# A change to a kernel

A Trainium2 kernel in raw Bass. Each change is traced through the code before it is run; then its result is given, and at the end why.

## The inputs

From the reference program:

~~~python
kernel_name = 'mk_macaron_d1_jaxref_r8_d6a8ef'
~~~

The reference program's inputs, by name, type and shape:

~~~text
L0_attn_x: float32 [8, 512, 128]
L0_attn_w_qkv: float32 [128, 384]
L0_attn_w_out: float32 [128, 128]
L0_attn_b_out: float32 [128]
L0_attn_gamma: float32 [128]
L0_attn_beta: float32 [128]
L0_ffn_ln_gamma: float32 [128]
L0_ffn_ln_beta: float32 [128]
L0_ffn_fc1_q: int32 [128, 512]
L0_ffn_fc1_scales: float32 [1, 512]
L0_ffn_fc1_bias: float32 [512]
L0_ffn_fc2_q: int32 [512, 128]
L0_ffn_fc2_scales: float32 [4, 128]
L0_ffn_fc2_bias: float32 [128]
~~~

## The kernel

This version passes the check below. Parts that the changes do not touch are left out, as marked.

~~~python
from contextlib import ExitStack
import concourse.bass as bass
from concourse import mybir
F32 = mybir.dt.float32
F32R = mybir.dt.float32r
I32 = mybir.dt.int32
ACT = mybir.ActivationFunctionType
ALU = mybir.AluOpType
P = 128
B, S, D = 8, 512, 128
H, HD = 16, 8
F = 512
TT = S // P
FT = F // P
HG = 4
NG = H // HG
NP, PH = NG // 2, 2 * HG
STEPS = NG * TT
ROW = P // HG
SLOTS = ROW // HD
QK_SCALES = (HD ** -0.5, 1.0)
VW = P // HG
HW = VW // 2
QB = S // VW
LN_EPS = 1e-5
KERN_EPS = 1e-6
ZERO_POINT = 128.0
FIRST_FILLS = ["hT", "fc1.0", "fc1.1", "fc1.2", "fc1.3", "fc2", "uT", "v", "k", "q"]
PRE_FILLS = ["hT", "fc1.0", "fc1.1", "fc1.2", "fc1.3", "fc2", "uT", "k", "q", "v"]
BESIDE = ["load_x", "xr", "x1_beta", "u_bias"]
POST_FILLS = ["hT", "fc1.0", "fc1.1", "fc1.2", "fc1.3", "fc2"]
FIRST_PARTS = [("k0", 0), ("q0", 0), ("q0", 1), ("k0", 1)]
PE_FIRST = [
    "warm_up.8", "weights.b1", "first.hT.0", "first.fc1.0.0", "first.fc1.1.0", "first.hT.1", "first.low.0.0",
    "first.fc1.2.0", "first.fc1.3.0", "first.low.1.0", "first.low.2.0", "first.low.3.0",
    "first.fc1.0.1", "first.low.0.1", "first.fc1.1.1", "first.low.1.1", "first.fc1.2.1", "first.low.2.1",
    "first.fc1.3.1", "first.low.3.1", "first.fc2.0.0",
    "first.fc2.0.1", "first.fc2.1.0", "first.fc2.2.0", "first.fc2.3.0", "first.fc2.1.1", "first.fc2.2.1",
    "first.fc2.3.1", "warm_up.7", "first.uT.0", "first.k0.0", "first.uT.1", "first.q0.0", "first.q0.1", "first.v.0",
    "first.k0.1"
]
PE_START = [
    (["first.v.1", "first.k.1"], []),
    (["first.q.1"], ["pre.hT@1"]),
    ([], []),
    (["pre.fc1.0@1"], []),
    (["pre.fc1.1@1"], []),
    (["pre.fc1.2@1"], []),
    (["pre.fc1.3@1"], []),
    (["pre.fc2.0@1"], ["pre.fc2.1@1"]),
    (["pre.fc2.2@1", "pre.fc2.3@1"], []),
    ([], []),
    ([], []),
    ([], ["pre.uT@1"]),
    ([], ["pre.k@1"]),
    ([], ["pre.q@1"]),
    ([], ["pre.v@1"]),
    (["pre.hT@2"], []),
]
PE_ORDER = [
# ... lines 61 to 72 left out
    ([], ["pre.k@1", "post.fc1.1@-1"]),
    ([], ["pre.q@1", "post.fc1.2@-1"]),
    ([], ["pre.v@1"]),
    (["post.fc1.3@-1", "pre.hT@2"], []),
]
BARE_STEPS = (3, 4, 5, 6, 7, 8, 10)
PE_LAST = ([], [
    "post.fc2.0@-2", "post.fc2.1@-2", "post.fc2.2@-2", "last.op.0@-1", "last.op.1@-1", "post.fc2.3@-2", "warm_up.23@-1",
    "last.hT.0@-1", "last.fc1.0.0@-1", "last.fc1.1.0@-1", "last.fc1.2.0@-1", "last.hT.1@-1", "last.fc1.3.0@-1",
    "last.low.0.0@-1", "last.low.1.0@-1", "last.low.2.0@-1", "last.low.3.0@-1", "last.fc1.0.1@-1", "last.fc1.1.1@-1",
    "last.low.0.1@-1", "last.fc1.2.1@-1", "last.low.1.1@-1", "last.fc1.3.1@-1", "last.low.2.1@-1", "last.low.3.1@-1",
    "last.fc2.0.0@-1", "last.fc2.0.1@-1", "last.fc2.1.0@-1", "last.fc2.2.0@-1", "last.fc2.1.1@-1", "last.fc2.3.0@-1",
    "last.fc2.2.1@-1", "last.fc2.3.1@-1"
])
ACT_FIRST = [
    "weights.w1_hi", "first.hT.0", "first.hT.1", "first.fc1.0.1", "first.fc1.1.1",
    "first.fc1.2.1", "first.fc1.3.1", "first.uT.0", "first.t_u.0", "first.uT.1", "first.k0.0", "first.q0.0",
    "first.t_u.1", "first.q0.1", "first.v.0", "first.k0.1"
]
ACT_START = [
    ["first.v.1", "first.k.1"],
    ["first.q.1"],
    ["pre.hT@1", "pre.load_x@2"],
    ["pre.fc1.0@1"],
    ["pre.fc1.1@1"],
    ["pre.fc1.2@1"],
    ["pre.fc1.3@1"],
    [],
    [],
    [],
    [],
    ["pre.uT@1"],
    ["pre.k@1"],
    ["pre.q@1"],
# ... lines 107 to 109 left out
ACT_ORDER = [
# ... lines 111 to 127 left out
ACT_LAST = [
# ... lines 129 to 131 left out
DVE_FIRST = [
    "weights.slots", "first.x_stats.0", "first.x_stats.1", "weights.w1", "first.x_apply.0", "weights.w1_lo",
    "first.x_apply.1", "first.hT.0", "weights.b1", "first.hT.1", "weights.w2", "weights.w_qkv", "first.xr.1",
    "pre.x_stats@1", "first.x1.0", "first.x1_stats.0", "first.x1.1", "first.x1_stats.1", "first.u_apply.0",
    "first.u_apply.1", "first.uT.0", "first.uT.1", "first.k0.0", "first.q0.0", "first.q0.1", "first.k0.1"
]
DVE_START = [
    ["first.k_lo.1"],
    ["first.q_lo.1"],
    ["pre.hT@1"],
    [],
    ["pre.x_stats@2"],
    [],
    [],
    [],
    ["pre.x1@1"],
    ["pre.x1_stats@1"],
    [],
    [],
    ["oT.0", "den.0", "pre.k_lo@1"],
    ["pre.q_lo@1"],
    ["a.0"],
    ["pre.hT@2"],
]
DVE_ORDER = [
# ... lines 157 to 173 left out
DVE_LAST = [
# ... lines 175 to 179 left out
POOL_FIRST = [
# ... lines 181 to 183 left out
POOL_START = [
# ... lines 185 to 187 left out
POOL_ORDER = [
# ... lines 189 to 204 left out
]
POOL_LAST = [
    "last.y_stats.0@-1", "last.y_stats.1@-1", "last.x2_stats.0@-1", "last.x2_stats.1@-1", "last.mix@-1"
]
def heads_of(g):
    return slice(PH * (g // 2) + g % 2, PH * (g // 2 + 1), 2)
def tasks(b, names):
    for entry in names:
        name, _, offset = entry.partition("@")
        stage, _, what = name.partition(".")
        batch = b + int(offset or 0)
        if 0 <= batch < B and ((stage, batch) not in (("pre", 0), ("post", B - 1)) or what in BESIDE):
            yield stage, what, batch
def build(nc, x, w_qk, w_v, w_out, fc1_q, fc2_q, fc2_scales, columns, lines, out):
    x_rows = x.rearrange("b (p t) d -> b p t d", t=TT)
    out_rows = out.rearrange("b (p t) d -> b p t d", t=TT)
    with ExitStack() as ctx:
        def sb(name, shape, dtype=F32):
            return ctx.enter_context(nc.sbuf_tensor(name, shape, dtype))
        def psum(name, shape):
            return ctx.enter_context(nc.psum_tensor(name, shape, F32))
        def sem(name):
            return ctx.enter_context(nc.semaphore(name))
# ... lines 228 to 233 left out
        wqk_hi, wqk_lo = sb("wqk_hi", [P, 4, D], F32R), sb("wqk_lo", [P, 4, D], F32R)
# ... lines 235 to 257 left out
            def x(self, b):
                return self.two_x[b % len(self.two_x)]
            def n(self, fill):
                return self.fills.index(fill) + 1
            def n_at_edge(self, fill):
                return (FIRST_FILLS if self.fills is PRE_FILLS else self.fills).index(fill) + 1
# ... lines 264 to 277 left out
        pre, post = Stage("pre", PRE_FILLS, 2), Stage("post", POST_FILLS, 1)
        norm_x, norm_x1 = Norm("norm_x", True), Norm("norm_x1", False)
        norm_y, norm_x2 = Norm("norm_y", False), Norm("norm_x2", True)
        def cols_of(h):
            return slice(S // 2 * h, S // 2 * (h + 1))
        def tiles_of(h):
            return range(TT // 2 * h, TT // 2 * (h + 1))
        def rows_in(h):
            return slice(TT // 2 * h, TT // 2 * (h + 1))
        def half_bank(st, h):
            return ((pre, post) if st is pre else (post, pre))[h].bank
        def turn_bank(st, h):
            return half_bank(pre, h) if st is pre else (pre.bank, o_bank[0])[h]
        def of_half(first, whole, h, b):
            return (first, 1) if h == 0 else (whole, b + 1)
        def filled(st, h, fill):
            n = st.n_at_edge(fill)
            return (st.full_a, n) if h == 0 else (st.full, len(st.fills) * (0 if st is pre else B - 1) + n)
        def emptied(st, h, fill):
            if st is post and fill.startswith("fc1"):
                return last_silu, int(fill[-1]) + 1
            if st is post and h == 1:
                return last_free, ("hT", "fc2").index(fill) + 1
            if h == 1 or fill.startswith("fc1"):
                return st.free, len(st.fills) * (0 if st is pre else B - 1) + st.n_at_edge(fill)
            return st.free_a, st.n_at_edge(fill) - (FT if fill != "hT" else 0)
        def free_before(st, b, fill):
            return len(st.fills) * b + st.n(fill) - 1
        def first_bank(i, h):
            return scores[1][:, h, cols_of(h)] if i == 0 else (scores[0][:, 0, :], o_bank[0])[h][:, cols_of(h)]
        def first_high(i):
            return (post.t_hi, post.t_lo)[i]
        def copied(g, b):
            return 64 * (b + 1 if g > 0 else b)
# ... lines 312 to 314 left out
        qk_parts = [sb("q_parts", [P, 2, S], F32R), sb("k_parts", [P, 2, S], F32R)]
# ... lines 316 to 318 left out
        probs = sb("probs", [P, 2, HG, S])
# ... lines 320 to 326 left out
        scores = [psum(f"scores{i}", [P, 2, S]) for i in range(2)]
# ... lines 328 to 334 left out
        w1_ready, w2_ready, wqkv_ready = sem("w1_ready"), sem("w2_ready"), sem("wqkv_ready")
        ident_ready, ident_zero, warm_ready, v_ready = sem("ident_ready"), sem("ident_zero"), sem("warm_ready"), sem("v_ready")
        x_loaded = [sem(f"x_loaded{i}") for i in range(2)]
        high_in = [sem("q_high_in"), sem("k_high_in")]
        qk_in = [sem(f"qk_in{g}") for g in range(NG)]
        slots_link, slots_ready = sem("slots_link"), sem("slots_ready")
        first_made, first_high_in, first_in = sem("first_made"), sem("first_high_in"), sem("first_in")
        v_in, v_in_a = sem("v_in"), sem("v_in_first_half")
        u_rows, u_rows_by_t, u_hi_in, u_lo_in = (sem("u_rows"), sem("u_rows_by_t"), sem("u_hi_in"),
                                                  sem("u_lo_in"))
        last_silu, last_free = sem("last_silu"), sem("last_bank_free_second_half")
        u_hi_a, u_lo_a, x_loaded_a = sem("u_hi_first_half"), sem("u_lo_first_half"), sem("x_loaded_first_half")
        op_a, y_a, y_link_a, x2_a = (sem("op_first_half"), sem("y_first_half"), sem("y_link_first_half"),
                                     sem("x2_first_half"))
        scores_done = [sem(f"scores_done{i}") for i in range(2)]
        probs_done = [sem(f"probs_done{i}") for i in range(2)]
        pv_done = sem("pv_done")
        o_read, a_done, aT_in = sem("o_read"), sem("a_done"), sem("aT_in")
        op_done, y_done = sem("op_done"), sem("y_done")
        norm_link = sem("norm_link")
        x1_beta_in, u_bias_in = sem("x1_beta_in"), sem("u_bias_in")
        y_link, yn_in, yg_in, x2_done = sem("y_link"), sem("yn_in"), sem("yg_in"), sem("x2_done")
        out_stored = sem("out_stored")
        block = ctx.enter_context(nc.Block())
        def rows_to(op, g, first):
            return op[first::2, g, :].bitcast(F32)
        def rows_of(i, parts, g):
            return qk_parts[i][ROW * g:ROW * (g + 1), parts, :].bitcast(F32)
# ... lines 363 to 398 left out
        def _(pe):
            mm, transpose = nc.tensor.matmul, nc.tensor.transpose
            def next_fill(st, b, fill):
                if free_before(st, b, fill) > 0:
                    pe.wait_ge(st.free, free_before(st, b, fill))
            def warm_up(n):
                for _ in range(n):
                    mm(o_bank[1][:, 0:P], ident[:, :], ident[:, :], start=True, stop=True)
            def keep_warm(n):
                pe.wait_ge(pre.free, len(PRE_FILLS) * B)
                for _ in range(n):
                    mm(pre.bank[:, 0:P], ident[:, :], ident[:, :], start=True, stop=True)
            def transposes(st, b, rows, done):
                pe.wait_ge(done, b + 1)
                for t in range(TT):
                    last = transpose(st.bank[:, P * t:P * (t + 1)], rows[:, t, :], ident[:, :])
                last.then_inc(st.full, 1)
            def by_tokens(into, tokens, t, w, start, stop):
                for j in range(HG):
                    part = slice(P * t + VW * j, P * t + VW * (j + 1))
                    last = mm(into[VW * j:VW * (j + 1), P * t:P * (t + 1)], tokens[:, part], w, start=start, stop=stop)
                return last
            def two_products(into, w_hi, w_lo, t_hi):
                mm(into, w_hi, t_hi, start=True, stop=False)
                mm(into, w_lo, t_hi, start=False, stop=False)
            def ffn(st, b, what):
# ... lines 425 to 438 left out
                elif what.startswith("fc2"):
                    f = int(what[-1])
                    if f == 0:
                        next_fill(st, b, "fc2")
                    pe.wait_ge(st.free, len(st.fills) * b + st.n(f"fc1.{f}"))
                    for t in range(TT):
                        last = by_tokens(st.bank, st.y[:, f, :], t, w2[:, f, :], f == 0 and t == 0, f == FT - 1 and t == TT - 1)
                    if f == FT - 1:
                        last.then_inc(st.full, 1)
            def step_scores(b, s):
                g, kt = divmod(s, TT)
# ... lines 450 to 452 left out
                    pe.wait_ge(first_in, 4)
                if kt == 0 and copied(g, b) > 0:
                    pe.wait_ge(qk_in[g], copied(g, b))
                for j in range(2):
                    for i in range(2):
                        if STEPS * b + s > 0:
                            pe.wait_ge(probs_done[i], 2 * STEPS * b + 2 * s - 1 + j)
                        rows = slice(ROW * (2 * i + j), ROW * (2 * i + j + 1))
                        mm(scores[i][:, j, :], k_op[rows, g, P * kt:P * (kt + 1)], q_op[rows, g, :],
                           start=True, stop=True).then_inc(scores_done[i], 1)
            def step_values(b, s):
                g, kt = divmod(s, TT)
                pair, odd = divmod(g, 2)
# ... lines 466 to 471 left out
                        pe.wait_ge(first_in, 4)
                    if g == 2 and b == 0:
                        pe.wait_ge(*emptied(pre, 1, "k"))
                    if not odd and NP * b + pair - 1 > 0:
                        pe.wait_ge(o_read, NP * b + pair - 1)
                for i in range(2):
                    pe.wait_ge(probs_done[i], 2 * STEPS * b + 2 * s + 2)
                for j in range(HG):
                    last = mm(o_bank[pair][VW * j:VW * (j + 1), :], v_op[:, kt, heads_of(g).start + 2 * j, :],
                              probs[:, s % 2, j, :], start=(odd == 0 and kt == 0), stop=(odd == 1 and kt == TT - 1))
                last.then_inc(pv_done, 1)
            def task(stage, what, b):
                if stage == "pre":
# ... lines 485 to 488 left out
                    elif what in ("q", "k"):
# ... lines 490 to 493 left out
                        pe.wait_ge(u_lo_in, b + 1)
                        mm(pre.bank[:, :], wqk_hi[:, i, :], pre.t_lo[:, :], start=False, stop=True).then_inc(pre.full, 1)
                    elif what == "v":
                        pe.wait_ge(pre.free, per * b + pre.n("uT"))
                        next_fill(pre, b, "v")
                        for t in range(TT):
# ... lines 500 to 515 left out
            def edge(st, b, what, h):
                cols, into = cols_of(h), half_bank(st, h)
                done = st.full if h else st.full_a
                if what in ("hT", "uT"):
# ... lines 520 to 524 left out
                    for t in tiles_of(h):
# ... lines 526 to 529 left out
                        last = transpose(turn_bank(st, h)[:, P * t:P * (t + 1)], rows[:, t, :], ident[:, :])
                    last.then_inc(done, 1)
                elif what.startswith("fc1"):
                    f = int(what[-1])
                    weights, to = slice(P * f, P * (f + 1)), scores[f // 2][:, f % 2, cols]
                    pe.wait_ge(*of_half(st.t_hi_a, st.t_hi_in, h, b))
                    if st is pre:
                        pe.wait_ge(w1_ready, 1)
                    else:
                        for i in range(2):
                            pe.wait_ge(probs_done[i], 2 * STEPS * B)
                    two_products(to, w1_hi[:, weights], w1_lo[:, weights], st.t_hi[:, cols])
                elif what.startswith("low"):
                    f = int(what[-1])
                    weights, to = slice(P * f, P * (f + 1)), scores[f // 2][:, f % 2, cols]
                    pe.wait_ge(*emptied(st, h, "hT"))
                    mm(to, w1_hi[:, weights], st.t_lo[:, cols], start=False, stop=True).then_inc(done, 1)
                elif what.startswith("fc2"):
                    f = int(what[-1])
# ... lines 549 to 551 left out
                    if st is post and f == 0 and h == 0:
                        pe.wait_ge(post.free, len(post.fills) * b)
                    elif st is post and f == 0:
                        pe.wait_ge(*emptied(post, 0, "hT"))
# ... lines 556 to 558 left out
                    if f == FT - 1:
                        last.then_inc(done, 1)
                elif what in ("q0", "k0"):
                    i = "qk".index(what[0])
                    pe.wait_ge(wqkv_ready, 1)
                    pe.wait_ge(*emptied(pre, 1, "fc1.3"))
                    pe.wait_ge(b1_ready, 1)
                    pe.wait_ge(*of_half(u_hi_a, u_hi_in, h, b))
                    two_products(first_bank(i, h), wqk_hi[:, 2 + i, :], wqk_lo[:, 2 + i, :], pre.t_hi[:, cols])
                    pe.wait_ge(*of_half(u_lo_a, u_lo_in, h, b))
                    mm(first_bank(i, h), wqk_hi[:, 2 + i, :], pre.t_lo[:, cols], start=False, stop=True).then_inc(first_made, 1)
                elif what in ("q", "k"):
                    i = "qk".index(what)
                    to = all_heads[i][:, :]
                    if what == "q":
                        pe.wait_ge(*emptied(pre, 1, "v"))
                    two_products(to, wqk_hi[:, i, :], wqk_lo[:, i, :], pre.t_hi[:, :])
                    mm(to, wqk_hi[:, i, :], pre.t_lo[:, :], start=False, stop=True).then_inc(done, 1)
                elif what == "v":
                    pe.wait_ge(wv_loaded, 16)
                    pe.wait_ge(*emptied(pre, h, "uT"))
                    for t in tiles_of(h):
                        last = by_tokens(into, t_u, t, wv[:, :], True, True)
                    last.then_inc(done, 1)
                elif what == "op":
                    pe.wait_ge(wo_loaded, 16)
                    pe.wait_ge(aT_in, b + 1)
                    if h == 0:
                        pe.wait_ge(pre.free, len(PRE_FILLS) * B)
                    for t in tiles_of(h):
                        last = by_tokens((pre.bank, o_bank[0])[h], aT, t, wo[:, :], True, True)
                    last.then_inc(op_done if h else op_a, 1)
            def bias_of_beta():
                pe.wait_ge(cols_loaded, 16)
                pe.wait_ge(w_link, 1)
                for f in range(FT):
                    last = mm(o_bank[0][:, f:f + 1], w1[:, P * f:P * (f + 1)], be_col, start=True, stop=True)
                last.then_inc(b1_added, 1)
            def work(b, names):
                for stage, what, tb in tasks(b, names):
                    if stage == "warm_up":
                        warm_up(int(what))
                    elif what == "b1":
                        bias_of_beta()
                    elif stage in ("first", "last"):
                        edge(pre if stage == "first" else post, tb, what[:-2], int(what[-1]))
                    else:
                        task(stage, what, tb)
# ... lines 607 to 624 left out
        def _(act):
            activation = nc.scalar.activation
            act.dma_start(pre.x(0)[:, rows_in(0), :], x_rows[0][:, rows_in(0), :]).then_inc(x_loaded_a, 16)
            act.dma_start(col_consts[:, :], columns.rearrange("(p n) -> p n", p=P)).then_inc(cols_loaded, 16)
            act.dma_start(rows4[:, :, :], lines.unsqueeze(0).to_broadcast([P, 4, D])).then_inc(rows_loaded, 16)
            def ffn(st, b, what):
                per = len(st.fills)
                if what == "hT":
                    act.wait_ge(st.full, per * b + st.n("hT"))
                    activation(st.t_hi[:, :], st.bank[:, :], ACT.Copy).then_inc(st.t_hi_in, 1)
                elif what.startswith("fc1"):
                    f = int(what[-1])
                    act.wait_ge(st.full, per * b + st.n(what))
                    activation(st.y[:, f, :], st.bank[:, :], ACT.Silu, bias=b1_sum[:, f:f + 1],
                               scale=s1_col[:, f:f + 1]).then_inc(st.free, 1)
            def task(stage, what, b):
                if stage == "pre":
                    per = len(PRE_FILLS)
                    if what == "uT":
                        act.wait_ge(pre.full, per * b + pre.n("uT"))
                        activation(pre.t_hi[:, :], pre.bank[:, :], ACT.Copy).then_inc(u_hi_in, 1)
                        activation(t_u[:, :], pre.bank[:, :], ACT.Copy).then_inc(pre.free, 1)
                    elif what in ("q", "k"):
                        i = "qk".index(what)
                        if what == "k" and b > 0:
                            for g in range(NG):
                                if copied(g, b - 1) > 0:
                                    act.wait_ge(qk_in[g], copied(g, b - 1))
                        act.wait_ge(pre.full, per * b + pre.n(what))
                        activation(qk_parts[i][:, 0, :], pre.bank[:, :], ACT.Copy, scale=QK_SCALES[i]).then_inc(high_in[i], 1)
                    elif what == "v":
                        if b > 0:
# ... lines 657 to 679 left out
            def edge(st, b, what, h):
# ... lines 681 to 685 left out
                elif what.startswith("fc1"):
# ... lines 687 to 690 left out
                    activation(st.y[:, f, :], scores[f // 2][:, f % 2, :], ACT.Silu, bias=b1_sum[:, f:f + 1],
                               scale=s1_col[:, f:f + 1]).then_inc(done, 1)
                elif what == "uT":
                    act.wait_ge(*filled(pre, h, "uT"))
                    activation(pre.t_hi[:, cols], into[:, cols], ACT.Copy).then_inc(u_hi_in if h else u_hi_a, 1)
                elif what == "t_u":
                    act.wait_ge(*of_half(u_lo_a, u_lo_in, h, b))
                    activation(t_u[:, cols], into[:, cols], ACT.Copy).then_inc(done, 1)
                elif what in ("q0", "k0"):
                    i = "qk".index(what[0])
                    act.wait_ge(slots_ready, 2)
                    act.wait_ge(first_made, FIRST_PARTS.index((what, h)) + 1)
                    activation(first_high(i)[:, cols], first_bank(i, h), ACT.Copy, scale=sign_slot[:, i:i + 1]
                               ).then_inc(first_high_in, 1)
                elif what in ("q", "k"):
                    i = "qk".index(what)
                    act.wait_ge(*filled(pre, 1, what))
                    activation(qk_parts[i][:, 0, :], all_heads[i][:, :], ACT.Copy, scale=QK_SCALES[i]).then_inc(high_in[i], 1)
                elif what == "v":
                    act.wait_ge(*filled(pre, h, "v"))
                    activation(v_rows[:, rows_in(h), :], into[:, cols].rearrange("p (t d) -> p t d", d=D), ACT.Copy
                               ).then_inc(done, 1)
                elif what == "store":
                    act.wait_ge(*emptied(post, h, "fc2"))
                    act.dma_start(out_rows[b][:, rows_in(h), :], o_rows[:, rows_in(h), :]).then_inc(out_stored, 16)
            def prepare_w1_hi():
                act.wait_ge(w_link, 1)
                act.wait_ge(cols_loaded, 16)
                activation(w1_hi[:, :], w1[:, :], ACT.Copy, scale=g_col).then_inc(w_link, 1)
            def work(b, names):
                for stage, what, tb in tasks(b, names):
                    if stage == "weights":
                        prepare_w1_hi()
                    elif stage in ("first", "last"):
                        edge(pre if stage == "first" else post, tb, what[:-2], int(what[-1]))
                    else:
                        task(stage, what, tb)
            act.wait_ge(warm_ready, 1)
            activation(warm[:, 1:2], warm[:, 0:1], ACT.Silu)
            work(0, ACT_FIRST)
            for b in range(B):
                for s, beside in enumerate(ACT_ORDER if b > 0 else ACT_START):
                    if STEPS * b + s - 1 > 0:
                        act.wait_ge(pv_done, STEPS * b + s - 1)
                    for j in range(2):
                        act.wait_ge(scores_done[0], 2 * STEPS * b + 2 * s + j + 1)
                        activation(probs[:, s % 2, j, :], scores[0][:, j, :], ACT.Relu).then_inc(probs_done[0], 1)
                    work(b, beside)
            work(B, ACT_LAST)
            act.wait_ge(out_stored, 16 * (B + 1))
        @block.vector
        def _(dve):
            v = nc.vector
            def prepare_slots():
                dve.wait_ge(ident_ready, 1)
                by_slot = ident[:, :].rearrange("p (r c) -> p r c", c=SLOTS)
                v.tensor_reduce(low_slot[:, 0:1], by_slot[:, :, 1::2], mybir.AxisListType.XY, ALU.add)
                v.tensor_reduce(low_slot[:, 1:2], by_slot[:, :, 2:4], mybir.AxisListType.XY, ALU.add).then_inc(slots_link, 1)
                dve.wait_ge(slots_link, 1)
                for i in range(2):
                    v.tensor_scalar(sign_slot[:, i:i + 1], low_slot[:, i:i + 1], 2.0 * QK_SCALES[i], -QK_SCALES[i],
                                    ALU.mult, ALU.add).then_inc(slots_ready, 1)
                dve.wait_ge(slots_ready, 2)
                v.tensor_scalar(low_slot[:, 0:1], low_slot[:, 0:1], QK_SCALES[0], None, ALU.mult
                                ).then_inc(slots_ready, 1)
            def prepare_w1():
                dve.wait_ge(w1_loaded, 16)
                v.tensor_scalar(w1[:, :], w1_int[:, :], -ZERO_POINT, None, ALU.add).then_inc(w_link, 1)
            def prepare_w1_lo():
                dve.wait_ge(w_link, 2)
                v.scalar_tensor_tensor(w1_lo[:, :], w1[:, :], g_col, w1_hi[:, :].bitcast(F32),
                                       ALU.mult, ALU.subtract).then_inc(w1_ready, 1)
            def prepare_b1():
                dve.wait_ge(b1_added, 1)
                dve.wait_ge(cols_loaded, 16)
                v.tensor_tensor(b1_sum[:, :], o_bank[0][:, 0:FT], s1_col, ALU.mult).then_inc(b1_link, 1)
                dve.wait_ge(b1_link, 1)
                v.tensor_tensor(b1_sum[:, :], b1_sum[:, :], b1_col, ALU.add).then_inc(b1_ready, 1)
            def prepare_w2():
                dve.wait_ge(w2_loaded, 32)
                v.tensor_scalar(w2[:, :, :], w2_int[:, :, :], 0.25, -0.25 * ZERO_POINT, ALU.mult, ALU.add).then_inc(w2_link, 1)
                dve.wait_ge(w2_link, 1)
                v.tensor_tensor(w2[:, :, :], w2[:, :, :], s2_rows[:, :, :], ALU.mult).then_inc(w2_ready, 1)
            def prepare_qkv():
                dve.wait_ge(wqkv_loaded, 16)
                v.tensor_copy(wqk_hi[:, :, :], wqk[:, :, :]).then_inc(wqk_link, 1)
                dve.wait_ge(wqk_link, 1)
                v.tensor_tensor(wqk_lo[:, :, :], wqk[:, :, :], wqk_hi[:, :, :].bitcast(F32), ALU.subtract
                                ).then_inc(wqkv_ready, 1)
            def row_stats(norm, b, rows):
                for t in range(TT):
                    last = v.bn_stats(norm.stats[:, t, :], rows[:, t, :])
                last.then_inc(norm.counted, 1)
                dve.wait_ge(norm.counted, b + 1)
                if b > 0:
                    dve.wait_ge(norm.shift_in, b)
                    if norm.twice:
                        dve.wait_ge(norm.mix_in, 2 * b)
                for t in range(TT):
                    last = v.bn_aggr(norm.mv[:, t, :], norm.stats[:, t, :])
                last.then_inc(norm.measured, 1)
            def low_t(st, hi_in, count, done):
                dve.wait_ge(hi_in, count)
                v.tensor_tensor(st.t_lo[:, :], st.bank[:, :], st.t_hi[:, :].bitcast(F32), ALU.subtract
                                ).then_inc(done, 1)
# ... lines 796 to 871 left out
            def half_stats(norm, b, rows, h):
                for t in tiles_of(h):
                    last = v.bn_stats(norm.stats[:, t, :], rows[:, t, :])
                last.then_inc(norm.counted if h else norm.counted_a, 1)
                dve.wait_ge(*of_half(norm.counted_a, norm.counted, h, b))
                if b > 0:
                    dve.wait_ge(norm.shift_in, b)
                    if norm.twice:
                        dve.wait_ge(norm.mix_in, 2 * b)
                for t in tiles_of(h):
                    last = v.bn_aggr(norm.mv[:, t, :], norm.stats[:, t, :])
                last.then_inc(norm.measured if h else norm.measured_a, 1)
            def normalise(norm, b, dst, rows, i, done, by_t, h):
                dve.wait_ge(*of_half(norm.measured_a, norm.measured, h, b))
                dve.wait_ge(*of_half(norm.rs_a, norm.rs_in, h, b))
                for t in tiles_of(h):
                    v.tensor_scalar(dst[:, t, :], rows[:, t, :], norm.mv[:, t, 0:1], norm.rs[:, i, t:t + 1],
                                    ALU.subtract, ALU.mult).then_inc(by_t if t < TT - 1 else done, 1)
            def edge(st, b, what, h):
# ... lines 891 to 919 left out
                elif what == "x1":
                    dve.wait_ge(*filled(pre, h, "fc2"))
                    dve.wait_ge(pre.res, b + 1)
                    v.tensor_tensor(x1[:, ts, :], into[:, cols].rearrange("p (t d) -> p t d", d=D), pre.xr[:, ts, :], ALU.add
                                    ).then_inc(done, 1)
                elif what == "x1_stats":
                    dve.wait_ge(*emptied(pre, h, "fc2"))
# ... lines 927 to 933 left out
                elif what in ("q0", "k0"):
                    i = "qk".index(what[0])
                    dve.wait_ge(slots_ready, 3)
                    dve.wait_ge(first_high_in, FIRST_PARTS.index((what, h)) + 1)
                    v.scalar_tensor_tensor((q_op, k_op)[i][:, 0, cols], first_bank(i, h), low_slot[:, i:i + 1],
                                           first_high(i)[:, cols].bitcast(F32), ALU.mult, ALU.subtract).then_inc(first_in, 1)
                elif what in ("q_lo", "k_lo"):
                    i = "qk".index(what[0])
                    dve.wait_ge(high_in[i], 1)
                    v.scalar_tensor_tensor(qk_parts[i][:, 1, :], all_heads[i][:, :], QK_SCALES[i],
                                           qk_parts[i][:, 0, :].bitcast(F32), ALU.mult, ALU.subtract).then_inc(done, 1)
                elif what == "y":
                    dve.wait_ge(*of_half(op_a, op_done, h, b))
                    dve.wait_ge(u_bias_in, b + 1)
                    v.tensor_tensor(y_rows[:, ts, :], (pre.bank, o_bank[0])[h][:, cols].rearrange("p (t d) -> p t d", d=D),
                                    u1_bias[:, b % 2, ts, :], ALU.add).then_inc(y_done if h else y_a, 1)
                elif what == "y_stats":
# ... lines 951 to 974 left out
                elif what == "out":
# ... lines 976 to 978 left out
                    v.tensor_tensor(o_rows[:, ts, :], into[:, cols].rearrange("p (t d) -> p t d", d=D), post.xr[:, ts, :],
                                    ALU.add).then_inc(done, 1)
            def work(b, names):
                prepare = {"slots": prepare_slots, "w1": prepare_w1, "w1_lo": prepare_w1_lo, "b1": prepare_b1, "w2": prepare_w2,
                           "w_qkv": prepare_qkv}
                for stage, what, tb in tasks(b, names):
                    if stage == "weights":
                        prepare[what]()
                    elif stage in ("first", "last"):
                        edge(pre if stage == "first" else post, tb, what[:-2], int(what[-1]))
                    else:
                        task(stage, what, tb)
            work(0, DVE_FIRST)
            for b in range(B):
                for s, beside in enumerate(DVE_ORDER if b > 0 else DVE_START):
                    if STEPS * b + s - 1 > 0:
                        dve.wait_ge(pv_done, STEPS * b + s - 1)
                    for j in range(2):
                        dve.wait_ge(scores_done[1], 2 * STEPS * b + 2 * s + j + 1)
                        v.tensor_scalar(probs[:, s % 2, 2 + j, :], scores[1][:, j, :], 0.0, None, ALU.max
                                        ).then_inc(probs_done[1], 1)
                    work(b, beside)
            work(B, DVE_LAST)
        @block.gpsimd
        def _(pool):
            p = nc.gpsimd
            p.memset(warm[:, :], 0.0).then_inc(warm_ready, 1)
# ... lines 1006 to 1014 left out
            def prepare_b2():
                pool.wait_ge(rows_loaded, 16)
                p.tensor_scalar(b2_quarter[:, :], b2_rows, 0.25, 0.0, ALU.mult, ALU.add).then_inc(b2_ready, 1)
            def deviations(norm, b):
                i = 1 if norm.twice else 0
# ... lines 1020 to 1046 left out
            def normalise(norm, b, dst, rows, i):
                pool.wait_ge(norm.shift_in, b + 1)
                for t in range(TT):
                    last = p.tensor_scalar(dst[:, t, :], rows[:, t, :], norm.rs[:, i, t:t + 1],
                                           norm.shift[:, i, t:t + 1], ALU.mult, ALU.add)
                return last
            def mix(norm, b):
                pool.wait_ge(norm.mean_in, b + 1)
                p.tensor_scalar(norm.var[:, 0, :], norm.mv[:, :, 1], 1.0, LN_EPS, ALU.mult, ALU.add).then_inc(norm.half_in, 1)
                pool.wait_ge(norm.half_in, 3 * b + 1)
                p.tensor_tensor(norm.rs[:, 0, :], norm.var[:, 0, :], minus_half[:, 0, :], ALU.pow).then_inc(norm.half_in, 1)
                pool.wait_ge(norm.half_in, 3 * b + 2)
                p.tensor_tensor(norm.shift[:, 0, :], norm.minus_mean[:, :], norm.rs[:, 0, :], ALU.mult
                                ).then_inc(norm.half_in, 1)
                p.tensor_scalar(norm.mix[:, 0, :], norm.rs[:, 0, :], 0.5, 1.0, ALU.mult, ALU.add).then_inc(norm.mix_in, 1)
                pool.wait_ge(norm.half_in, 3 * (b + 1))
                p.tensor_scalar(norm.mix[:, 1, :], norm.shift[:, 0, :], 0.5, 0.0, ALU.mult, ALU.add).then_inc(norm.mix_in, 1)
# ... lines 1064 to 1080 left out
            def values(g, ts):
                heads, first = heads_of(g), HW * (g % 2)
                rows = v_rows[:, ts, :].rearrange("p t (h d) -> p t h d", d=HD)[:, :, heads, :]
                by_one = v_op[:, ts, heads, first + HD:first + HD + 1].to_broadcast([P, ts.stop - ts.start, HG, HD])
                return p.tensor_tensor(v_op[:, ts, heads, first:first + HD], rows, by_one, ALU.mult)
            def first_values(h):
                pool.wait_ge(v_ready, 3)
                pool.wait_ge(*emptied(pre, h, "v"))
                values(0, rows_in(h)).then_inc(v_in if h else v_in_a, 1)
# ... lines 1090 to 1156 left out
            def work(b, names):
                for stage, what, tb in tasks(b, names):
                    if (stage, what) == ("last", "mix"):
                        mix(norm_x2, tb)
                    elif what.startswith("v_in"):
                        first_values(int(what[-1]))
                    elif stage in ("first", "last"):
                        norm = {"x_stats": norm_x, "x1_stats": norm_x1, "y_stats": norm_y, "x2_stats": norm_x2}[what[:-2]]
                        half_deviations(norm, tb, int(what[-1]))
                    else:
                        task(stage, what, tb)
# ... lines 1168 to 1173 left out
_INS = ['L0_ffn_fc1_q', 'L0_ffn_fc2_q', 'L0_ffn_fc2_scales']
_COLUMNS = ['L0_ffn_fc1_scales', 'L0_ffn_fc1_bias', 'L0_ffn_ln_gamma', 'L0_ffn_ln_beta']
_LINES = ['L0_ffn_fc2_bias', 'L0_attn_gamma', 'L0_attn_beta', 'L0_attn_b_out']
def kernel(**inputs):
# ... lines 1178 to 1183 left out
    def given(name, a):
        arrays[f"in_{name}_dram"] = a
        args.append(nc.dram_tensor(f"in_{name}_dram", a.shape, _mybir.dt.from_np(a.dtype), kind="ExternalInput").ap())
# ... lines 1187 to 1199 left out
    out = nc.dram_tensor("out_0_dram", (B, S, D), F32, kind="ExternalOutput").ap()
# ... lines 1201 to 1204 left out
~~~

## The check

Each version is built for the chip and then run in the instruction-level simulator with its race detector on. The run must end, and the outputs must be finite and agree with the reference within bounds. A version can fail by a data race, a semaphore race, a deadlock, NaN or inf, wrong values, a read of memory that it has not written, or a refusal by the build. The simulator fills memory that was never written with NaN and refuses most reads of bytes that still belong to an earlier tile.

## Change 1, to the kernel above

~~~diff
--- before.py
+++ after.py
@@ -25,30 +25,30 @@
 LN_EPS = 1e-5
 KERN_EPS = 1e-6
 ZERO_POINT = 128.0
-FIRST_FILLS = ["hT", "fc1.0", "fc1.1", "fc1.2", "fc1.3", "fc2", "uT", "v", "k", "q"]
+FIRST_FILLS = ["hT", "fc1.0", "fc1.1", "fc1.2", "fc1.3", "fc2", "uT", "v.0", "v.1", "k"]
 PRE_FILLS = ["hT", "fc1.0", "fc1.1", "fc1.2", "fc1.3", "fc2", "uT", "k", "q", "v"]
 BESIDE = ["load_x", "xr", "x1_beta", "u_bias"]
 POST_FILLS = ["hT", "fc1.0", "fc1.1", "fc1.2", "fc1.3", "fc2"]
 FIRST_PARTS = [("k0", 0), ("q0", 0), ("q0", 1), ("k0", 1)]
 PE_FIRST = [
-    "warm_up.8", "weights.b1", "first.hT.0", "first.fc1.0.0", "first.fc1.1.0", "first.hT.1", "first.low.0.0",
-    "first.fc1.2.0", "first.fc1.3.0", "first.low.1.0", "first.low.2.0", "first.low.3.0",
-    "first.fc1.0.1", "first.low.0.1", "first.fc1.1.1", "first.low.1.1", "first.fc1.2.1", "first.low.2.1",
-    "first.fc1.3.1", "first.low.3.1", "first.fc2.0.0",
-    "first.fc2.0.1", "first.fc2.1.0", "first.fc2.2.0", "first.fc2.3.0", "first.fc2.1.1", "first.fc2.2.1",
-    "first.fc2.3.1", "warm_up.7", "first.uT.0", "first.k0.0", "first.uT.1", "first.q0.0", "first.q0.1", "first.v.0",
-    "first.k0.1"
+    "warm_up.11", "first.hT.0", "weights.b1", "first.hT.1", "first.fc1.0.0", "first.low.0.0", "first.fc1.1.0",
+    "first.low.1.0", "first.fc1.0.1", "first.low.0.1", "first.fc1.2.0", "first.low.2.0", "first.fc1.1.1",
+    "first.low.1.1", "first.fc1.2.1", "first.low.2.1", "first.fc1.3.0", "first.low.3.0", "first.fc1.3.1",
+    "first.low.3.1", "first.fc2.0.0", "first.fc2.0.1", "first.fc2.1.0", "first.fc2.2.0", "first.fc2.3.0",
+    "first.fc2.1.1", "first.fc2.2.1", "first.fc2.3.1", "warm_up.8", "first.uT.0", "first.k0.0", "first.uT.1",
+    "first.k0_low.0", "first.q0.0", "first.q0_low.0", "first.q0.1", "first.q0_low.1", "first.v.0", "first.k0.1",
+    "first.k0_low.1"
 ]
 PE_START = [
-    (["first.v.1", "first.k.1"], []),
-    (["first.q.1"], ["pre.hT@1"]),
+    (["first.v.1", "first.k.1"], ["pre.hT@1"]),
+    (["first.q.1"], ["pre.fc1.0@1"]),
+    ([], ["pre.fc1.1@1"]),
+    ([], ["pre.fc1.2@1"]),
+    ([], ["pre.fc1.3@1"]),
+    ([], ["pre.fc2.0@1"]),
+    (["pre.fc2.1@1", "pre.fc2.2@1"], ["pre.fc2.3@1"]),
     ([], []),
-    (["pre.fc1.0@1"], []),
-    (["pre.fc1.1@1"], []),
-    (["pre.fc1.2@1"], []),
-    (["pre.fc1.3@1"], []),
-    (["pre.fc2.0@1"], ["pre.fc2.1@1"]),
-    (["pre.fc2.2@1", "pre.fc2.3@1"], []),
+    ([], []),
     ([], []),
     ([], []),
     ([], ["pre.uT@1"]),
@@ -76,6 +76,7 @@
     (["post.fc1.3@-1", "pre.hT@2"], []),
 ]
 BARE_STEPS = (3, 4, 5, 6, 7, 8, 10)
+THREE_BY_ACT = (0, 1, 2, 5, 6, 14)
 PE_LAST = ([], [
     "post.fc2.0@-2", "post.fc2.1@-2", "post.fc2.2@-2", "last.op.0@-1", "last.op.1@-1", "post.fc2.3@-2", "warm_up.23@-1",
     "last.hT.0@-1", "last.fc1.0.0@-1", "last.fc1.1.0@-1", "last.fc1.2.0@-1", "last.hT.1@-1", "last.fc1.3.0@-1",
@@ -91,12 +92,12 @@
 ]
 ACT_START = [
     ["first.v.1", "first.k.1"],
-    ["first.q.1"],
-    ["pre.hT@1", "pre.load_x@2"],
-    ["pre.fc1.0@1"],
-    ["pre.fc1.1@1"],
+    ["pre.hT@1", "first.q.1", "pre.fc1.0@1"],
+    ["pre.fc1.1@1", "pre.load_x@2"],
     ["pre.fc1.2@1"],
     ["pre.fc1.3@1"],
+    [],
+    [],
     [],
     [],
     [],
@@ -137,15 +138,15 @@
 ]
 DVE_START = [
     ["first.k_lo.1"],
-    ["first.q_lo.1"],
-    ["pre.hT@1"],
+    ["pre.hT@1", "first.q_lo.1"],
+    [],
     [],
     ["pre.x_stats@2"],
-    [],
     [],
     [],
     ["pre.x1@1"],
     ["pre.x1_stats@1"],
+    [],
     [],
     [],
     ["oT.0", "den.0", "pre.k_lo@1"],
@@ -208,6 +209,10 @@
 ]
 def heads_of(g):
     return slice(PH * (g // 2) + g % 2, PH * (g // 2 + 1), 2)
+def by_act(b, s):
+    return [(0, 0), (0, 1), (1, 1)] if b == B - 1 and s in THREE_BY_ACT else [(0, 0), (0, 1)]
+def by_dve(b, s):
+    return [bank for bank in ((1, 0), (1, 1)) if bank not in by_act(b, s)]
 def tasks(b, names):
     for entry in names:
         name, _, offset = entry.partition("@")
@@ -291,9 +296,17 @@
         def of_half(first, whole, h, b):
             return (first, 1) if h == 0 else (whole, b + 1)
         def filled(st, h, fill):
+            if fill == "v":
+                return pre.full, pre.n_at_edge(f"v.{h}")
+            if fill == "q":
+                return q_made, 1
             n = st.n_at_edge(fill)
             return (st.full_a, n) if h == 0 else (st.full, len(st.fills) * (0 if st is pre else B - 1) + n)
         def emptied(st, h, fill):
+            if fill == "v":
+                return pre.free, pre.n_at_edge(f"v.{h}")
+            if fill == "q":
+                return q_taken, 1
             if st is post and fill.startswith("fc1"):
                 return last_silu, int(fill[-1]) + 1
             if st is post and h == 1:
@@ -338,6 +351,7 @@
         high_in = [sem("q_high_in"), sem("k_high_in")]
         qk_in = [sem(f"qk_in{g}") for g in range(NG)]
         slots_link, slots_ready = sem("slots_link"), sem("slots_ready")
+        q_made, q_taken = sem("first_q_made"), sem("first_q_taken")
         first_made, first_high_in, first_in = sem("first_made"), sem("first_high_in"), sem("first_in")
         v_in, v_in_a = sem("v_in"), sem("v_in_first_half")
         u_rows, u_rows_by_t, u_hi_in, u_lo_in = (sem("u_rows"), sem("u_rows_by_t"), sem("u_hi_in"),
@@ -347,7 +361,7 @@
         op_a, y_a, y_link_a, x2_a = (sem("op_first_half"), sem("y_first_half"), sem("y_link_first_half"),
                                      sem("x2_first_half"))
         scores_done = [sem(f"scores_done{i}") for i in range(2)]
-        probs_done = [sem(f"probs_done{i}") for i in range(2)]
+        probs_done = [[sem(f"probs_done{i}_{j}") for j in range(2)] for i in range(2)]
         pv_done = sem("pv_done")
         o_read, a_done, aT_in = sem("o_read"), sem("a_done"), sem("aT_in")
         op_done, y_done = sem("op_done"), sem("y_done")
@@ -456,7 +470,7 @@
                 for j in range(2):
                     for i in range(2):
                         if STEPS * b + s > 0:
-                            pe.wait_ge(probs_done[i], 2 * STEPS * b + 2 * s - 1 + j)
+                            pe.wait_ge(probs_done[i][j], STEPS * b + s)
                         rows = slice(ROW * (2 * i + j), ROW * (2 * i + j + 1))
                         mm(scores[i][:, j, :], k_op[rows, g, P * kt:P * (kt + 1)], q_op[rows, g, :],
                            start=True, stop=True).then_inc(scores_done[i], 1)
@@ -475,7 +489,8 @@
                     if not odd and NP * b + pair - 1 > 0:
                         pe.wait_ge(o_read, NP * b + pair - 1)
                 for i in range(2):
-                    pe.wait_ge(probs_done[i], 2 * STEPS * b + 2 * s + 2)
+                    for j in range(2):
+                        pe.wait_ge(probs_done[i][j], STEPS * b + s + 1)
                 for j in range(HG):
                     last = mm(o_bank[pair][VW * j:VW * (j + 1), :], v_op[:, kt, heads_of(g).start + 2 * j, :],
                               probs[:, s % 2, j, :], start=(odd == 0 and kt == 0), stop=(odd == 1 and kt == TT - 1))
@@ -537,7 +552,8 @@
                         pe.wait_ge(w1_ready, 1)
                     else:
                         for i in range(2):
-                            pe.wait_ge(probs_done[i], 2 * STEPS * B)
+                            for j in range(2):
+                                pe.wait_ge(probs_done[i][j], STEPS * B)
                     two_products(to, w1_hi[:, weights], w1_lo[:, weights], st.t_hi[:, cols])
                 elif what.startswith("low"):
                     f = int(what[-1])
@@ -565,6 +581,8 @@
                     pe.wait_ge(b1_ready, 1)
                     pe.wait_ge(*of_half(u_hi_a, u_hi_in, h, b))
                     two_products(first_bank(i, h), wqk_hi[:, 2 + i, :], wqk_lo[:, 2 + i, :], pre.t_hi[:, cols])
+                elif what in ("q0_low", "k0_low"):
+                    i = "qk".index(what[0])
                     pe.wait_ge(*of_half(u_lo_a, u_lo_in, h, b))
                     mm(first_bank(i, h), wqk_hi[:, 2 + i, :], pre.t_lo[:, cols], start=False, stop=True).then_inc(first_made, 1)
                 elif what in ("q", "k"):
@@ -573,13 +591,13 @@
                     if what == "q":
                         pe.wait_ge(*emptied(pre, 1, "v"))
                     two_products(to, wqk_hi[:, i, :], wqk_lo[:, i, :], pre.t_hi[:, :])
-                    mm(to, wqk_hi[:, i, :], pre.t_lo[:, :], start=False, stop=True).then_inc(done, 1)
+                    mm(to, wqk_hi[:, i, :], pre.t_lo[:, :], start=False, stop=True).then_inc(q_made if what == "q" else done, 1)
                 elif what == "v":
                     pe.wait_ge(wv_loaded, 16)
                     pe.wait_ge(*emptied(pre, h, "uT"))
                     for t in tiles_of(h):
                         last = by_tokens(into, t_u, t, wv[:, :], True, True)
-                    last.then_inc(done, 1)
+                    last.then_inc(pre.full, 1)
                 elif what == "op":
                     pe.wait_ge(wo_loaded, 16)
                     pe.wait_ge(aT_in, b + 1)
@@ -631,6 +649,8 @@
                 per = len(st.fills)
                 if what == "hT":
                     act.wait_ge(st.full, per * b + st.n("hT"))
+                    if st is pre and b == 1:
+                        act.wait_ge(q_made, 1)
                     activation(st.t_hi[:, :], st.bank[:, :], ACT.Copy).then_inc(st.t_hi_in, 1)
                 elif what.startswith("fc1"):
                     f = int(what[-1])
@@ -709,7 +729,7 @@
                 elif what == "v":
                     act.wait_ge(*filled(pre, h, "v"))
                     activation(v_rows[:, rows_in(h), :], into[:, cols].rearrange("p (t d) -> p t d", d=D), ACT.Copy
-                               ).then_inc(done, 1)
+                               ).then_inc(pre.free, 1)
                 elif what == "store":
                     act.wait_ge(*emptied(post, h, "fc2"))
                     act.dma_start(out_rows[b][:, rows_in(h), :], o_rows[:, rows_in(h), :]).then_inc(out_stored, 16)
@@ -732,9 +752,9 @@
                 for s, beside in enumerate(ACT_ORDER if b > 0 else ACT_START):
                     if STEPS * b + s - 1 > 0:
                         act.wait_ge(pv_done, STEPS * b + s - 1)
-                    for j in range(2):
-                        act.wait_ge(scores_done[0], 2 * STEPS * b + 2 * s + j + 1)
-                        activation(probs[:, s % 2, j, :], scores[0][:, j, :], ACT.Relu).then_inc(probs_done[0], 1)
+                    for i, j in by_act(b, s):
+                        act.wait_ge(scores_done[i], 2 * STEPS * b + 2 * s + j + 1)
+                        activation(probs[:, s % 2, 2 * i + j, :], scores[i][:, j, :], ACT.Relu).then_inc(probs_done[i][j], 1)
                     work(b, beside)
             work(B, ACT_LAST)
             act.wait_ge(out_stored, 16 * (B + 1))
@@ -941,7 +961,8 @@
                     i = "qk".index(what[0])
                     dve.wait_ge(high_in[i], 1)
                     v.scalar_tensor_tensor(qk_parts[i][:, 1, :], all_heads[i][:, :], QK_SCALES[i],
-                                           qk_parts[i][:, 0, :].bitcast(F32), ALU.mult, ALU.subtract).then_inc(done, 1)
+                                           qk_parts[i][:, 0, :].bitcast(F32), ALU.mult, ALU.subtract
+                                           ).then_inc(q_taken if what == "q_lo" else done, 1)
                 elif what == "y":
                     dve.wait_ge(*of_half(op_a, op_done, h, b))
                     dve.wait_ge(u_bias_in, b + 1)
@@ -993,10 +1014,10 @@
                 for s, beside in enumerate(DVE_ORDER if b > 0 else DVE_START):
                     if STEPS * b + s - 1 > 0:
                         dve.wait_ge(pv_done, STEPS * b + s - 1)
-                    for j in range(2):
-                        dve.wait_ge(scores_done[1], 2 * STEPS * b + 2 * s + j + 1)
-                        v.tensor_scalar(probs[:, s % 2, 2 + j, :], scores[1][:, j, :], 0.0, None, ALU.max
-                                        ).then_inc(probs_done[1], 1)
+                    for i, j in by_dve(b, s):
+                        dve.wait_ge(scores_done[i], 2 * STEPS * b + 2 * s + j + 1)
+                        v.tensor_scalar(probs[:, s % 2, 2 * i + j, :], scores[i][:, j, :], 0.0, None, ALU.max
+                                        ).then_inc(probs_done[i][j], 1)
                     work(b, beside)
             work(B, DVE_LAST)
         @block.gpsimd
~~~

### Trace

1. The hunks in order.
 - FIRST_FILLS: `"v","k","q"` becomes `"v.0","v.1","k"`; this renumbers `pre.full`/`pre.free`.
 - PE_FIRST and PE_START: new PE order; `k0`/`q0` split off `*_low`; batch 1's `pre.hT` and fc1/fc2 move earlier.
 - THREE_BY_ACT, `by_act`, `by_dve`: in the last batch ACT takes `scores[1][:,1]` at six steps.
 - ACT_START, DVE_START: tasks move earlier.
 - `filled`/`emptied`: cases for "v" and "q"; new semaphores `q_made`, `q_taken`.
 - `probs_done` becomes 2×2, with new waits in scores, values and the last fc1.
 - PE `q`, `v`; ACT `hT`, `v`; DVE `q_lo`: other increments, and a `q_made` wait in ACT `hT`.
 - ACT and DVE loops run over `by_act`/`by_dve`.

2. Do the lists keep 16 entries? PE_START: seven new entries (0 to 6), four empty ones (7 to 10), then `pre.uT@1` at 11 as before. ACT_START: fc1.2 and fc1.3 at 3 and 4, two new empties at 5 and 6, the later entries unmoved. DVE_START: x_stats at 4, x1 at 7, x1_stats at 8, three empties, `oT.0` at 12. All line up.

3. Count `pre.full` at the edge. hT.1 gives 1, low.0.1 to low.3.1 give 2 to 5, fc2 gives 6, uT.1 gives 7, v.0 gives 8, v.1 gives 9, k.1 gives 10. FIRST_FILLS gives v.0=8, v.1=9, k=10. The next fill, `pre.hT@1`, makes 11, and ACT waits for `per * b + st.n("hT")` = 11. q adds to `q_made` instead. The counts agree.

4. Count `pre.free`. t_u.1 is the seventh by `st.n_at_edge`; ACT then does v.0 (8) and v.1 (9), and DVE `k_lo` makes 10. Can DVE's increment overtake ACT's? `k_lo` waits `high_in[1]`, which ACT raises in `first.k.1`, after `first.v.1` in its strict FIFO, so 9 precedes 10. DVE `low_t` for batch 1 makes 11, after `k_lo` on the same queue. ACT's fc1.0@1 makes 12 only after PE consumed `low_t`'s result. Totals stay at ten per batch, so `len(PRE_FILLS) * B` still holds.

5. `free_a`/`full_a` lose v.0. PE's v.0 waits `emptied(pre,0,"uT")` = 7−4 = 3 on `free_a`, met by hT, fc2 and t_u. `first_values` calls `emptied(pre,h,"v")`, now 8 and 9 on `pre.free`. Those are exactly the ACT copies into `v_rows`.

6. Does the new fc1 order break accumulation? The order for f=0 is fc1.0.0, low.0.0, then fc1.0.1, low.0.1; f=1, 2 and 3 likewise finish low.f.0 before fc1.f.1. No open group is cleared. The low.f.1 increments still run 0, 1, 2, 3.

7. The split k0/q0: k0.0 opens `scores[0][:,0]`, uT.1 writes the other half bank, k0_low.0 closes the group. q0.0 and q0.1 use the two banks of `scores[1]`, k0.1 uses `o_bank[0]`. No foreign start falls inside a group. `first_made` rises for k0.0, q0.0, q0.1, k0.1, matching FIRST_PARTS. `what[:-2]` gives "k0_low", which misses the `("q0", "k0")` tuple and meets its own branch; the `u_lo` wait went with it.

8. Moving weights.b1 after hT.0: could it deadlock? DVE_FIRST has w1, x_apply.0, w1_lo, x_apply.1, hT.0, b1, hT.1. PE's hT.0 needs x_apply.0; b1 needs `w_link` 1; PE's hT.1 needs x_apply.1, which DVE reaches before its b1. No cycle appears.

9. PE now transposes `pre.hT@1` before `first.q.1`. Does it destroy something q needs? PE's `hT` for batch 1 waits for `emptied(pre, 0, "v")`, now `pre.free` ≥ 8, so v.0's copy out of `pre.bank` is finished. The line defining `all_heads` is left out; `q` waits for v.1's bank, `half_bank(pre,1)` = `post.bank`, which suggests q's output is there. No printed line puts q in `pre.bank`.

10. q reads `pre.t_hi` and `pre.t_lo`. ACT's `pre.hT@1` overwrites `t_hi`; it is held by `act.wait_ge(q_made, 1)`, raised by q's last matmul. DVE's `low_t` overwrites `t_lo`, but waits `hi_in`, raised after that ACT instruction. Both overwrites are ordered after q.

11. Run step 1 for deadlock. PE: q.1 (needs free 9), later fc1.0@1 (needs free 11 and `t_hi`). ACT: Relu of step 1, hT@1 (full 11, q_made), q.1 high part, fc1.0@1. DVE: max of step 1, `low_t`, then `q_lo` (needs `high_in[0]`). None of these needs a result later in another queue. In step 2, fc1.1@1 needs free 12 from ACT's step 1. At step 5 fc2.0@1 needs 15, from ACT's step 4. DVE x1@1 at step 7 follows fc2.3 of PE's step 6. Pool's lists and PE's loop body are left out, so Pool's place for batch 1's rows cannot be checked.

12. `q_taken`: `emptied(pre,1,"q")` returns it and `q_lo` raises it once; `pre.free` no longer waits for q. Is `post.bank` later reused safely? DVE's `q_lo` precedes all of its later increments, and ACT's read precedes the Relus that PE awaits. The post fills of batch 1 follow those chains.

13. `probs_done[i][j]` rises once per step. Before scores s PE waits `STEPS*b+s`, which is all earlier steps; before values s it waits one more. For b=0, s=1 these are 1 and 2. For b=7, s=15 they are 127 and 128, and the last fc1 waits 128. Correct counts.

14. `probs_done[1][1]` has two incrementers, DVE normally and ACT at b=7, s in (0,1,2,5,6,14). Can they race? ACT's increment for s needs `scores_done[1]` ≥ 2·16·7+2s+2, whose matmul PE issued only after waiting for all s earlier increments. The return to DVE at s=3 is chained alike. `by_dve` leaves only (1,0), so each bank is taken once. ACT writes `probs[:, s%2, 3, :]` after `pv_done` ≥ 16b+s−1, covering the use two steps back. ACT and DVE read different banks.

15. Four more semaphores come in and no new SBUF tile. The new ACT operands are fp32 PSUM to SBUF, legal for that engine.

16. No fault was found. The riskiest new access is the early overwrite of `pre.t_hi` by batch 1's hT, closed by `act.wait_ge(q_made, 1)`. What remains is the unseen Pool order and the `all_heads` banks. The forecast is that the version passes.

Verdict before the run: it passes the check (chance of passing: 84 in 100).

### Result

The version passed the check. It also gave the right result on a Trainium2 chip.

## Why change 1 passed

A near version failed with a data race:

~~~text
RaceCondition: Single-core race (core 0)
WRITE(pre_t_hi) without proper synchronization with prior op READ(pre_t_hi) which is PE instruction #164, but this WRITE is only synchronized with PE instructions through #158.
Prior Instruction I-478 :  PE Matmult out=[dt.float32@post_bank_set:[[512, 128], [1, 512]]] in=[dt.float32r@pre_t_hi_set:[[512, 128], [1, 512]], dt.float32r@wqk_lo_set:[[512, 128], [1, 128]]] start_tensor_calc=False stop_tensor_calc=False tile_size=(128, 128) tile_position=(0, 0) 
[cut]
~~~

From that version to this one:

~~~diff
--- before.py
+++ after.py
@@ -92,6 +92,6 @@
 ]
 ACT_START = [
-    ["first.v.1", "first.k.1", "pre.hT@1"],
-    ["first.q.1", "pre.fc1.0@1"],
+    ["first.v.1", "first.k.1"],
+    ["pre.hT@1", "first.q.1", "pre.fc1.0@1"],
     ["pre.fc1.1@1", "pre.load_x@2"],
     ["pre.fc1.2@1"],
@@ -650,4 +650,6 @@
                 if what == "hT":
                     act.wait_ge(st.full, per * b + st.n("hT"))
+                    if st is pre and b == 1:
+                        act.wait_ge(q_made, 1)
                     activation(st.t_hi[:, :], st.bank[:, :], ACT.Copy).then_inc(st.t_hi_in, 1)
                 elif what.startswith("fc1"):
~~~

The weakest place is `pre.t_hi`. In PE_START, `pre.hT@1` now stands one entry before `first.q.1`: PE's q still reads `pre.t_hi[:, :]` in `two_products` and `pre.t_lo[:, :]` in its last product, while ACT's batch 1 `hT` overwrites `st.t_hi`. The fill count cannot order them: ACT waits for `pre.full` at `per * b + st.n("hT")`, which is 11, and that increment comes from the transposes; q increments `q_made` instead.

What holds is `act.wait_ge(q_made, 1)`, since `q_made` rises on q's last matmul, after all three reads were issued in order. DVE's overwrite of `t_lo` follows through `hi_in`.

The near version lacked that wait and put `pre.hT@1` one step earlier on ACT. Its message names a write of `pre_t_hi` synchronized with PE only through #158, against a read at #164: a matmul with `wqk_lo` into `post_bank`, start and stop both False. That is the second product of `two_products`, and it is q's: k's products were already covered, since ACT's `first.k.1` waits for `pre.full` 10 ahead of `pre.hT@1`. The rule, from code and message: a write needs a wait that covers the last reader on each other engine.

The trace in hindsight. The forecast was right, and step 10 decided it: the `q_made` wait orders both overwrites after q. The counts recomputed hold: `v.0` 8, `v.1` 9, `k` 10, batch 1's `hT` 11, and 128 for `probs_done` at the end.

The entry counts hold too. Step 2 says "seven new entries (0 to 6), four empty ones (7 to 10)" and "three empties" in DVE_START. The PE part is right: 0 to 6, then 7 to 10. In DVE_START, x1_stats at 8 is followed by 9, 10 and 11, so three is right too. 

Step 9 inferred q's bank from q's wait, as the line that defines `all_heads` is left out; the message's `post_bank` output supports it. Step 11 left Pool's order open; the pass settles it for the simulator, and the chip run gave the right result.

To carry over. When a fill that overwrites a shared operand is moved ahead of its last reader on another engine's queue, check that the overwriting engine has a wait, on that reader's own semaphore or through another engine as DVE's `hi_in` here, that covers that reader's last instruction, not merely one on the new fill's own count.
